# A change to a kernel

A Trainium2 kernel in raw Bass. Each change is traced through the code before it is run; then its result is given, and at the end why.

## The inputs

From the reference program:

~~~python
kernel_name = 'mk_sandwich_d1_jaxref_r2_dba93c'
_drawn_inputs = setup_inputs
def setup_inputs(seed: int=0):
    np.random.seed(seed)
    _w = jnp.asarray
    def _L0_attn_setup():
        import math
        import jax, jax.numpy as jnp
        import numpy as np
        B, S, D, H = (2, 1024, 512, 16)
        HD = D // H
        key = jax.random.key(seed)
        k1, k2, k3 = jax.random.split(key, 3)
        h = jax.random.normal(k1, (B, S, D), dtype=jnp.float32)
        Wqvk = jax.random.normal(k2, (D, 3 * D), dtype=jnp.float32) * (1.0 / math.sqrt(D))
        Wo = jax.random.normal(k3, (D, D), dtype=jnp.float32) * (1.0 / math.sqrt(D))
        return {'h': h, 'Wqvk': Wqvk, 'Wo': Wo}
    _L0_attn_in = _L0_attn_setup()
    def _L0_ffn_setup():
        import jax, jax.numpy as jnp
        import numpy as np
        B, S, D_MODEL, D_FF = (4, 1024, 512, 2048)
        def _quantum_transform(hidden, theta, w_real, w_imag):
            imag = w_imag * jnp.sin(theta + hidden * 0.1)
            quantum_phase = jnp.cos(theta) * w_real + jnp.sin(theta) * w_imag
            return hidden + quantum_phase * imag * 0.1
        key = jax.random.key(seed)
        ks = jax.random.split(key, 8)
        return {'x': jax.random.normal(ks[0], (B, S, D_MODEL), dtype=jnp.float32), 'W1': jax.random.normal(ks[1], (D_MODEL, D_FF), dtype=jnp.float32) * (1.0 / np.sqrt(D_MODEL)), 'b1': jnp.zeros((D_FF,), dtype=jnp.float32), 'quantum_phases': jax.random.normal(ks[2], (D_FF,), dtype=jnp.float32) * (2.0 * np.pi), 'quantum_weights_real': jax.random.normal(ks[3], (D_FF,), dtype=jnp.float32) * 0.1, 'quantum_weights_imag': jax.random.normal(ks[4], (D_FF,), dtype=jnp.float32) * 0.1, 'W2': jax.random.normal(ks[5], (D_FF, D_MODEL), dtype=jnp.float32) * (1.0 / np.sqrt(D_FF)), 'b2': jnp.zeros((D_MODEL,), dtype=jnp.float32)}
    _L0_ffn_in = _L0_ffn_setup()
    _d = {'L0_attn_h': _L0_attn_in['h'], 'L0_attn_Wqvk': _L0_attn_in['Wqvk'], 'L0_attn_Wo': _L0_attn_in['Wo'], 'L0_ffn_W1': _L0_ffn_in['W1'], 'L0_ffn_b1': _L0_ffn_in['b1'], 'L0_ffn_quantum_phases': _L0_ffn_in['quantum_phases'], 'L0_ffn_quantum_weights_real': _L0_ffn_in['quantum_weights_real'], 'L0_ffn_quantum_weights_imag': _L0_ffn_in['quantum_weights_imag'], 'L0_ffn_W2': _L0_ffn_in['W2'], 'L0_ffn_b2': _L0_ffn_in['b2']}
    _x0 = _d['L0_attn_h']
    _d['L0_attn_h'] = jax.random.normal(jax.random.fold_in(jax.random.key(seed), 1), (8, 1024, 512), dtype=_x0.dtype)
    del _x0
    return _d
def setup_inputs(seed=0):
    import zlib
    import numpy as np
    out = dict(_drawn_inputs(seed))
    spreads = {'L0_ffn_b1': (0.0, 0.1), 'L0_ffn_b2': (0.0, 0.1)}
    factors = {'L0_ffn_quantum_phases': 8.0,
     'L0_ffn_quantum_weights_real': 39.4,
     'L0_ffn_quantum_weights_imag': 8.0}
    for name, (base, spread) in spreads.items():
        noise = np.random.default_rng([zlib.crc32(name.encode()), seed]).standard_normal(out[name].shape)
        drawn = base * np.exp(spread * noise) if base else spread * noise
        out[name] = jnp.asarray(drawn.astype(out[name].dtype))
    for name, factor in factors.items():
        out[name] = (out[name] * factor).astype(out[name].dtype)
    return out
~~~

## The kernel

This version passes the check below. Parts that the changes do not touch are left out, as marked.

~~~python
import math
from contextlib import ExitStack
import concourse.bass as bass
from concourse import mybir
F32 = mybir.dt.float32
F32R = mybir.dt.float32r
BF16 = mybir.dt.bfloat16
F16 = mybir.dt.float16
I32 = mybir.dt.int32
ALU = mybir.AluOpType
ACT = mybir.ActivationFunctionType
AX_X = mybir.AxisListType.X
# ... lines 13 to 21 left out
HPG = P // HD
# ... lines 23 to 43 left out
def identity_matrix(pool, tile, sem, before=0):
# ... lines 45 to 48 left out
def qkv_phase(nc, x, w_qvk, q_pow2, q_scale, qk_parts, v_parts):
# ... lines 50 to 56 left out
    with ctx:
# ... lines 58 to 93 left out
        with nc.Block() as block:
# ... lines 95 to 143 left out
            def _(dve):
                steps = [0]
                def then(ins):
                    steps[0] += 1
                    ins.then_inc(vec_step, 1)
                    dve.wait_ge(vec_step, steps[0])
# ... lines 150 to 159 left out
                def ln_apply(n, e):
                    dve.wait_ge(rstd_done, n + 1)
                    for t in range(TPC):
                        last = dve.tensor_scalar(xin[:, e, t, :], xin[:, e, t, :], mv[:, e, t, 0:1],
                                                 rstd[:, e, t:t + 1], ALU.subtract, ALU.mult)
                    last.then_inc(normed, 1)
                def transposed_lo(n, e, k):
                    dve.wait_ge(tr_hi, KT * n + k + 1)
                    dve.scalar_tensor_tensor(xT[:, e, 1, k, :], pt[:, k % 2, :], XS, xT[:, e, 0, k, :], ALU.mult,
                                             ALU.subtract).then_inc(tr_lo, 1)
                def chunk(i, e, last):
# ... lines 171 to 173 left out
                    for kind, m in SCHED:
# ... lines 175 to 179 left out
                        if m < QK:
                            dve.scalar_tensor_tensor(stage[:, m % STAGE, 1], pm[:, m % BANKS, :], QS,
                                                     stage[:, m % STAGE, 0], ALU.mult, ALU.subtract
                                                     ).then_inc(out_lo, 1)
                        else:
                            t = m - QK
                            dve.scalar_tensor_tensor(vstage[:, t, :, 1, 0:HD],
                                                     pm[:, m % BANKS, :].rearrange("p (h f) -> p h f", f=HD), QS,
                                                     vstage[:, t, :, 0, 0:HD], ALU.mult, ALU.subtract
# ... lines 189 to 199 left out
                for k in range(KT):
                    dve.wait_ge(w_hi, k + 1)
                    dve.scalar_tensor_tensor(w[:, 1, k, :], raw[:, k, :], q_scale, w[:, 0, k, :], ALU.mult,
                                             ALU.subtract).then_inc(w_lo, 1)
# ... lines 204 to 236 left out
                    act.activation(w[:, 0, k, :], raw[:, k, :], ACT.Identity, scale=q_scale).then_inc(w_hi, 1)
                    if k + 2 < KT:
                        transposed_hi(0, 0, k + 2)
                with act.Fori(0, BATCH - 1) as i:
                    for e in range(2):
                        chunk(i, e, False)
                for e in range(2):
                    chunk(BATCH - 1, e, e == 1)
            @block.tensor
            def _(pe):
                def transposes(n, e, k, first=False):
                    if not (first and k < 2):
                        pe.wait_ge(tr_lo, KT * n + k - 1)
                    if k == 0:
                        pe.wait_ge(normed, n + 1)
                    for t in range(TPC):
                        last = pe.transpose(pt[:, k % 2, t * P:(t + 1) * P], xin[:, e, t, k * P:(k + 1) * P], ident[:, :])
                    last.then_inc(tr_done, 1)
                def output(n, e, m):
                    pe.wait_ge(out_lo, MM * n + m - BANKS + 1 + MM)
                    if m == 0:
                        pe.wait_ge(tr_lo, KT * n + KT)
                    terms = [(k, a, b) for k in range(KT) for a, b in PASSES]
                    for j, (k, a, b) in enumerate(terms):
                        if m < QK:
                            col = m * P if m < GROUPS else 2 * D + (m - GROUPS) * P
                            lhs, rhs = w[:, a, k, col:col + P], xT[:, e, b, k, :]
                        else:
                            lhs, rhs = xT[:, e, b, k, (m - QK) * P:(m - QK + 1) * P], w[:, a, k, D:2 * D]
                        last = pe.matmul(pm[:, m % BANKS, :], lhs, rhs, start=(j == 0), stop=(j == len(terms) - 1))
                    last.then_inc(mm_done, 1)
                def chunk(i, e, last):
                    n = 2 * i + e
                    for kind, m in SCHED:
                        if kind == "mm":
                            output(n, e, m)
                        elif not last:
                            transposes(n + 1, 1 - e, m)
                pe.wait_ge(const, 4)
                for k in range(2):
                    transposes(0, 0, k, first=True)
                pe.wait_ge(vec_step, KT + 1)
                pe.wait_ge(const, 5)
                pe.transpose(pm[0:1, 0, 0:P], top[:, :], ident[:, :]).then_inc(top_turned, 1)
                pe.wait_ge(vec_step, KT + 2)
                pe.matmul(pm[:, 1, 0:2], ones[:, :], top_row[:, :].to_broadcast([1, 2]), start=True, stop=True
                          ).then_inc(top_spread, 1)
                for k in range(2, KT):
                    transposes(0, 0, k, first=True)
                pe.wait_ge(const, 7)
                pe.wait_ge(w_lo, KT)
                with pe.Fori(0, BATCH - 1) as i:
                    for e in range(2):
                        chunk(i, e, False)
                for e in range(2):
                    chunk(BATCH - 1, e, e == 1)
QT = SEQ // P
QC = 256
TQ = QC // P
# ... lines 296 to 301 stand in the diff
    out = []
    for i in range(QT):
        for half in range(i // TPC + 1):
            n = min((i + 1) * P - half * CH, CH)
            per = CH // n
            out += [(i, half, list(range(h, h + per)), n) for h in range(0, HPG, per)]
    return out
LAG = 6
TURN_AT = [k + LAG + 2 for k in LAST_OF_C]
PIECES = score_pieces()
PIECES_AT = dict(enumerate((3, 3, 3, 2, 2, 2, 1, 2, 2, 3, 2, 2, 2, 2, 2, 3, 2)))
MAX_AT = 17
V_FREE_AT = LAG + 1
Q_FREE_AT = LAST_OF_C[CH // QC - 1] + 1
K_FREE_AT = max(k for k, (_c, j) in enumerate(STEPS) if j < TPC) + 1
WO_AT = list(range(10, 10 + 4 * QT, 4))
WO_AT_LAST = [10, 13, 16, 19, 22, 25, 28, 31]
WO_SMALL, WO_NORM, WO_OUT, WO_STORE = 1, 1, 2, 3
TAIL = WO_AT_LAST[-1] + WO_STORE + 1 - NS
assert sum(PIECES_AT.values()) == len(PIECES)
FIRST_OF_SECOND = next(m for m, (i, _half, _heads, _n) in enumerate(PIECES) if i >= TPC)
class Stage:
    def __init__(self, before, this, after):
        self.before, self.this, self.after = before, this, after
        self.wo_at = (WO_AT if after else WO_AT_LAST, WO_AT if this else WO_AT_LAST)
        self.slots = [(u, k) for u in range(UNITS if this else 1) for k in range(NS if this else TAIL)]
        self.work = self.shared_work()
    def earlier(self, u, k, lag):
        s = u * NS + k - lag
        if s < 0:
            return (s // NS, s % NS) if self.before else None
        return (s // NS, s % NS) if self.this else None
    def tiles(self, u, k, lag):
        s = u * NS + k - lag
        for m, (this, before) in enumerate(zip(*self.wo_at)):
            if s == this + (UNITS - 1) * NS and self.this:
                yield 0, m
            if s == before - NS and self.before:
                yield -1, m
    def shared_work(self):
        out = []
        for u, k in self.slots:
            if self.this and (u < UNITS - 1 or self.after):
                n = sum(PIECES_AT.get(kk, 0) for kk in range(k))
                out += [(u, k, "piece", u + 1, m) for m in range(n, n + PIECES_AT.get(k, 0))]
                if k == MAX_AT:
                    out.append((u, k, "max", u + 1, 0))
            for c, at in enumerate(TURN_AT):
                e = self.earlier(u, k, at)
                if e and e[1] == 0:
                    out.append((u, k, "turn", e[0], c))
        return out
    def at(self, u, k):
        return [(n, what, unit, m) for n, (uu, kk, what, unit, m) in enumerate(self.work) if (uu, kk) == (u, k)]
FIRST, MIDDLE, LAST, DRAIN = Stage(False, True, True), Stage(True, True, True), Stage(True, True, False), \
    Stage(True, False, False)
AHEAD = [("piece", m) for m in range(len(PIECES))] + [("max", 0)]
def work_before(i, stage):
    if stage is FIRST:
        return len(AHEAD)
    n = len(AHEAD) + len(FIRST.work) - len(MIDDLE.work)
    if stage is DRAIN:
        n += len(LAST.work) - len(MIDDLE.work)
    return n + len(MIDDLE.work) * i
assert len(MIDDLE.work) % 2 == 0
def wait(engine, sem, count):
    if not (isinstance(count, int) and count <= 0):
        engine.wait_ge(sem, count)
def attention_phase(nc, x, w_o, q_pow2, q_scale, qk_parts, v_parts, x1):
# ... lines 371 to 377 stand in the diff
    with ctx:
        def sb(name, shape, dt=F32):
            return ctx.enter_context(nc.sbuf_tensor("a_" + name, shape, dt))
        def ps(name, shape):
            return ctx.enter_context(nc.psum_tensor("a_" + name, shape, F32))
        def sem(name):
            return ctx.enter_context(nc.semaphore("a_" + name))
        wo = sb("wo", [P, 2, KT, D], F16)
        raw = sb("raw", [P, KT, D])
        amax = sb("amax", [P, KT])
        top, o_pow2, o_scale, exp_scale = (sb(n, [P, 1]) for n in ("top", "o_pow2", "o_scale", "exp_scale"))
        top_row, ones = sb("top_row", [1, 1]), sb("ones", [1, P])
        qp = [sb(f"qp{b}", [KM, HPG, SEQ], F16) for b in range(2)]
        kp = [sb(f"kp{b}", [KM, HPG, SEQ], F16) for b in range(2)]
        vt = sb("vt", [P, 2, QT, HPG * VH], F16)
        prob = sb("prob", [P, PR, HPG, QC])
        prob_hi = sb("prob_hi", [P, HR, HPG, QC], F16)
        prob_lo = sb("prob_lo", [P, HR, HPG, QC], F16)
        lift = sb("lift", [P, 1])
        ident = sb("ident", [P, P])
        identb, mask_q, mask_k = (sb(n, [P, P], BF16) for n in ("identb", "mask_q", "mask_k"))
        mx = sb("mx", [P, HPG, QT])
        mx2 = sb("mx2", [P, HPG, QT - TPC, 2])
        nm = sb("nm", [HPG * QT, 2, P], F16)
        rden = sb("rden", [P, TQ, HPG])
        o = sb("o", [P, 2, TQ, P])
        oT = sb("oT", [P, 2, GROUPS, SEQ], F16)
        stats = sb("stats", [P, YR, 6])
        seen = sb("seen", [P, 1])
        mv = sb("mv", [P, YR, 2])
        small = sb("small", [P, YR, 3])
        half = sb("half", [P, 1])
        eps = sb("eps", [P, 1])
        y = sb("y", [P, YR, D])
        xr = sb("xr", [P, 2, D])
        pw = ps("pw", [P, 2, CH])
        pst = ps("pst", [P, 2, HPG, QC])
        acc = ps("acc", [P, CH])
        pwo = ps("pwo", [P, D])
        w_loaded = [sem(f"w_loaded{n}") for n in range(KT)]
        w_hi, vec_step = sem("w_hi"), sem("vec_step")
        top_turned, top_spread = sem("top_turned"), sem("top_spread")
        const = sem("const")
        qk_loaded = [[sem(f"qk_loaded{b}{c}") for c in range(CPB)] for b in range(2)]
        v_loaded = [sem(f"v_loaded{b}") for b in range(2)]
        work_done, released = sem("work_done"), sem("released")
        max_ready, nm_hi, nm_stored = sem("max_ready"), sem("nm_hi"), sem("nm_stored")
        st_done, exp_done, hi_done = sem("st_done"), sem("exp_done"), sem("hi_done")
        lo_done, pv_done = sem("lo_done"), sem("pv_done")
        rden_done, o_done, oT_hi = sem("rden_done"), sem("o_done"), sem("oT_hi")
        stats_done, mv_done, small_done = sem("stats_done"), sem("mv_done"), sem("small_done")
        xr_loaded = [sem(f"xr_loaded{b}") for b in range(2)]
        wo_done, x_shifted, y_done = sem("wo_done"), sem("x_shifted"), sem("y_done")
        y_stored = [sem(f"y_stored{b}") for b in range(YR)]
        x_v = x.rearrange("b (t p) d -> b t p d", p=P)
        def load_qk(sp, i, u, c, q):
            i, g, b = i + u // UNITS, u % UNITS, u % 2
            m = g if q else GROUPS + g
            for term, part in enumerate((0, 1, 0) if q else (0, 0, 1)):
# ... lines 437 to 439 left out
        def load_v(sp, i, u):
            i, g, b = i + u // UNITS, u % UNITS, u % 2
# ... lines 442 to 445 left out
        with nc.Block() as wblock:
# ... lines 447 to 457 left out
                    sp.dma_start(raw[:, k, :], w_o[k * P:(k + 1) * P, :]).then_inc(w_loaded[k], 16)
                first_units(sp)
            @wblock.tensor
            def _(pe):
                pe.wait_ge(const, 9)
                pe.wait_ge(vec_step, KT + 1)
                pe.transpose(pw[0:1, 0, 0:P], top[:, :], ident[:, :]).then_inc(top_turned, 1)
                pe.wait_ge(vec_step, KT + 2)
                pe.matmul(pw[:, 1, 0:2], ones[:, :], top_row[:, :].to_broadcast([1, 2]), start=True, stop=True
                          ).then_inc(top_spread, 1)
            @wblock.vector
            def _(dve):
                steps = [0]
                def then(ins):
                    steps[0] += 1
                    ins.then_inc(vec_step, 1)
                    dve.wait_ge(vec_step, steps[0])
                for k in range(KT):
                    dve.wait_ge(w_loaded[k], 16)
                    then(dve.tensor_reduce(amax[:, k:k + 1], raw[:, k, :], AX_X, ALU.max, apply_absolute_value=True))
                power_of_two_steps(dve, then, amax[:, :], top[:, :], (top_turned, 1), pw[0:1, 0, 0:P], top_row[:, :],
                                   (top_spread, 1), pw[:, 1, 0:1], o_pow2[:, :], o_scale[:, :])
                then(dve.tensor_scalar(exp_scale[:, :], q_pow2, 1 / QS / XS, None, ALU.mult))
                then(dve.tensor_tensor(exp_scale[:, :], exp_scale[:, :], exp_scale[:, :], ALU.mult))
                then(dve.tensor_scalar(exp_scale[:, :], exp_scale[:, :], SCALE, None, ALU.mult))
                dve.wait_ge(const, 9)
                then(dve.tensor_scalar(o_pow2[:, :], o_scale[:, :], QS * XS, None, ALU.mult))
                then(dve.tensor_tensor(o_pow2[:, :], o_pow2[:, :], q_scale, ALU.mult))
                then(dve.tensor_tensor(o_pow2[:, :], o_pow2[:, :], o_pow2[:, :], ALU.mult))
                then(dve.tensor_tensor(eps[:, :], eps[:, :], o_pow2[:, :], ALU.mult))
                for k in range(KT):
                    dve.wait_ge(w_hi, k + 1)
                    dve.scalar_tensor_tensor(wo[:, 1, k, :], raw[:, k, :], o_scale[:, :], wo[:, 0, k, :], ALU.mult,
                                             ALU.subtract)
            @wblock.scalar
            def _(act):
                act.wait_ge(vec_step, KT + 6)
                for k in range(KT):
                    act.activation(wo[:, 0, k, :], raw[:, k, :], ACT.Identity, scale=o_scale[:, :]).then_inc(w_hi, 1)
            @wblock.gpsimd
            def _(pool):
                identity_matrix(pool, ident[:, :], const)
                pool.memset(identb[:, :], 0.0).then_inc(const, 1)
                pool.memset(mask_q[:, :], 0.0).then_inc(const, 1)
                pool.memset(mask_k[:, :], 0.0).then_inc(const, 1)
                pool.memset(half[:, :], -0.5)
                pool.memset(eps[:, :], EPS).then_inc(const, 1)
                pool.memset(ones[:, :], 1.0)
                pool.memset(lift[:, :], LIFT).then_inc(const, 1)
                for b in range(2):
                    pool.wait_ge(const, 7 + b)
                    pool.memset(kp[b][KQ:KM, :, :], MS).then_inc(const, 1)
                pool.wait_ge(const, 9)
                pool.affine_select(out=identb[:, :], in_=identb[:, :], compare_op=ALU.not_equal, fill=1.0, base=0,
                                   pattern=[[-1, P]], channel_multiplier=1)
                pool.affine_select(out=mask_q[:, :], in_=mask_q[:, :], compare_op=ALU.is_ge, fill=MASKED, base=0,
                                   pattern=[[-1, P]], channel_multiplier=1)
                pool.affine_select(out=mask_k[:, :], in_=mask_k[:, :], compare_op=ALU.is_ge, fill=MASKED, base=0,
                                   pattern=[[1, P]], channel_multiplier=-1)
        with nc.Block() as block:
# ... lines 518 to 523 stand in the diff
                    run(i, MIDDLE)
                run(BATCH - 1, LAST)
                run(BATCH, DRAIN)
            @block.sync
            def _(sp):
                x1_v = x1.rearrange("b (t p) d -> b t p d", p=P)
                def store_max(b):
                    for part in range(2):
                        sp.dma_start(qp[b][KQ + part:KQ + part + 1, :, :], nm[:, part, :]
                                     ).then_inc(nm_stored, 16)
                def run(i, stage):
                    for u, k in stage.slots:
                        v = UNITS * i + u
                        if k == 0 and stage.this and (u < UNITS - 1 or stage.after) and not (stage is FIRST and u == 0):
                            sp.wait_ge(st_done, NS * v)
                            load_qk(sp, i, u + 1, 1, True)
                            load_qk(sp, i, u + 1, 1, False)
                        if k == V_FREE_AT and stage.this and (u < UNITS - 1 or stage.after) and \
                                not (stage is FIRST and u == 0):
                            sp.wait_ge(pv_done, NS * v)
                            load_v(sp, i, u + 1)
                        if k == Q_FREE_AT and stage.this and (u < UNITS - 2 or stage.after):
                            sp.wait_ge(st_done, NS * v + Q_FREE_AT)
                            load_qk(sp, i, u + 2, 0, True)
                        if k == K_FREE_AT and stage.this and (u < UNITS - 2 or stage.after):
                            sp.wait_ge(st_done, NS * v + K_FREE_AT)
                            load_qk(sp, i, u + 2, 0, False)
                        for b, t in stage.tiles(u, k, WO_STORE):
                            sp.wait_ge(y_done, QT * (i + b) + t + 1)
                            sp.dma_start(x1_v[i + b + 2, t], y[:, t % YR, :]).then_inc(y_stored[t % YR], 16)
                            if t + 2 < QT:
                                load_x(sp, i + b, t + 2)
                            elif stage is not DRAIN:
                                load_x(sp, i + b + 1, t + 2 - QT)
                        if k == MAX_AT:
                            for at, what, unit, _m in stage.at(u, k):
                                if what == "max":
                                    sp.wait_ge(released, work_before(i, stage) + at + 1)
                                    store_max(unit % 2)
                sp.wait_ge(released, len(AHEAD))
                store_max(0)
                run_all(sp, run)
                for s in y_stored:
                    sp.wait_ge(s, 16 * BATCH * QT // YR)
            @block.tensor
            def _(pe):
                def piece(b, bank, m):
                    i, half_, heads, n = PIECES[m]
                    diagonal = half_ == i // TPC
                    for s, h in enumerate(heads):
                        last = pe.matmul(pw[:, bank, s * n:(s + 1) * n], qp[b][0:KQ, h, i * P:(i + 1) * P],
                                         kp[b][0:KQ, h, half_ * CH:half_ * CH + n], start=(s == 0), stop=not diagonal,
                                         skip_group_check=True)
                    if diagonal:
                        for s in range(len(heads)):
                            last = pe.matmul(pw[:, bank, (s + 1) * n - P:(s + 1) * n], identb[:, :], mask_q[:, :],
                                             start=False, stop=True, skip_group_check=True)
                    return last
                def shared(i, at, before, what, unit, m, stage):
                    bank = ((before if isinstance(before, int) else work_before(0, stage)) + at) % 2
                    wait(pe, released, before + at - 1)
                    if what == "piece":
                        b = unit % 2
                        if m in (0, FIRST_OF_SECOND):
                            pe.wait_ge(qk_loaded[b][int(m > 0)], 96 * (2 * i + unit // 2 + 1))
                        last = piece(b, bank, m)
                    elif what == "max":
                        pe.wait_ge(max_ready, UNITS * i + unit + 1)
                        last = pe.transpose(pw[0:HPG * QT, bank, 0:P], mx[:, :, :].rearrange("p h i -> p (h i)"),
                                            ident[:, :])
                    else:
                        pe.wait_ge(o_done, NC * (UNITS * i + unit) + m + 1)
                        for t in range(TQ):
                            last = pe.transpose(pw[:, bank, t * P:(t + 1) * P], o[:, m % 2, t, :], ident[:, :])
                    last.then_inc(work_done, 1)
                def project(i, before, b, t, stage):
                    n = QT * (i + b) + t
                    wait(pe, y_done, n)
                    if t % TQ == 0:
                        turn = next((n for n, it in enumerate(stage.work)
                                     if it[2:] == ("turn", UNITS * b + UNITS - 1, t // TQ)), -1)
                        pe.wait_ge(released, before + turn + 1)
                    terms = [(g, a, w) for g in range(GROUPS) for w, a in PASSES]
                    for j, (g, a, w) in enumerate(terms):
                        last = pe.matmul(pwo[:, :], oT[:, a, g, t * P:(t + 1) * P], wo[:, w, g, :], start=(j == 0),
                                         stop=(j == len(terms) - 1))
                    last.then_inc(wo_done, 1)
                def scores(i, u, k, heads):
                    c, j = STEPS[k]
                    b, slot, v, off = u % 2, k % 2, UNITS * i + u, first_query(k)
                    if heads[0] == 0:
                        if k == 0:
                            pe.wait_ge(nm_stored, 32 * v + 32)
                        wait(pe, exp_done, NS * v + k - 1)
                    diagonal = j >= TQ * c
                    for h in heads:
                        last = pe.matmul(pst[:, slot, h, off:QC], kp[b][:, h, j * P:(j + 1) * P],
                                         qp[b][:, h, c * QC + off:(c + 1) * QC], start=(h == heads[0]),
                                         stop=not diagonal, skip_group_check=True)
                    if diagonal:
                        for h in heads:
                            last = pe.matmul(pst[:, slot, h, off:off + P], identb[:, :], mask_k[:, :],
                                             start=False, stop=True, skip_group_check=True)
                    if heads[-1] == HPG - 1:
                        last.then_inc(st_done, 1)
                def weigh(i, u, k, t):
                    c, j = STEPS[k]
                    b, v = u % 2, UNITS * i + u
                    first = first_query(k) // P
# ... lines 633 to 639 stand in the diff
                        wait(pe, o_done, NC * v + c)
                    for h in range(HPG):
                        for part, low in ((prob_hi, 0), (prob_hi, VF), (prob_lo, 0)):
                            col = h * VH + low
                            last = pe.matmul(acc[:, (t * HPG + h) * VF:(t * HPG + h + 1) * VF],
                                             part[:, k % HR, h, t * P:(t + 1) * P], vt[:, b, j, col:col + VF],
                                             start=(j == 0 and t == 0 and h == 0 and part is prob_hi and not low),
                                             stop=(j == TQ * c + t and part is prob_lo), skip_group_check=True)
                    if t == TQ - 1:
                        last.then_inc(pv_done, 1)
                PARTS = 2 + TQ
                def run(i, stage):
                    before = work_before(i, stage)
                    for u, k in stage.slots:
                        e = stage.earlier(u, k, LAG)
                        items = stage.at(u, k)
                        for part in range(PARTS):
                            if part < 2 and stage.this:
                                scores(i, u, k, range(part * HPG // 2, (part + 1) * HPG // 2))
                            if part >= 2 and e:
                                weigh(i, *e, part - 2)
                            for at, what, unit, m in (items[part:part + 1] if part < PARTS - 1 else items[part:]):
                                shared(i, at, before, what, unit, m, stage)
                        for b, t in stage.tiles(u, k, 0):
                            project(i, before, b, t, stage)
                for at, (what, m) in enumerate(AHEAD):
                    shared(0, at, 0, what, 0, m, None)
                run_all(pe, run)
            @block.scalar
# ... lines 669 to 684 stand in the diff
                    act.activation(xr[:, t % 2, :], xr[:, t % 2, :], ACT.Identity, bias=small[:, t % YR, 2:3],
                                   scale=-1.0).then_inc(x_shifted, 1)
                def run(i, stage):
                    for u, k in stage.slots:
                        if stage.this:
                            exponentials(i, u, k)
                        e = stage.earlier(u, k, 1)
                        if e:
                            high(i, *e)
                        for b, t in stage.tiles(u, k, WO_NORM):
                            shift_x(i + b, t)
                run_all(act, run)
            @block.vector
            def _(dve):
                def maxima(i, at, before, what, unit, m, bank):
                    dve.wait_ge(work_done, before + at + 1)
                    if what == "piece":
                        qt, half_, heads, n = PIECES[m]
                        hh = slice(heads[0], heads[-1] + 1)
                        out = mx[:, hh, qt] if qt < TPC else mx2[:, hh, qt - TPC, half_]
                        src = pw[:, bank, 0:n * len(heads)].rearrange("p (h n) -> p h n", n=n)
                        dve.tensor_reduce(out, src, AX_X, ALU.max).then_inc(released, 1)
                        if m == len(PIECES) - 1:
                            dve.wait_ge(released, before + at + 1)
                            dve.tensor_reduce(mx[:, :, TPC:QT], mx2[:, :, :, :], AX_X, ALU.max).then_inc(max_ready, 1)
                    else:
                        v = UNITS * i + unit
                        wait(dve, nm_stored, 32 * v)
                        src = pw[0:HPG * QT, bank, 0:P]
                        dve.tensor_scalar(nm[:, 0, :], src, -1 / MS, None, ALU.mult).then_inc(nm_hi, 1)
                        dve.wait_ge(nm_hi, v + 1)
                        dve.scalar_tensor_tensor(nm[:, 1, :], src, -1 / MS, nm[:, 0, :], ALU.mult,
                                                 ALU.subtract).then_inc(released, 1)
                def normalise(i, u, c):
                    n = NC * (UNITS * i + u) + c
                    sums = acc[:, 0:TQ * HPG * VF].rearrange("p (t h f) -> p t h f", t=TQ, f=VF)
                    dve.wait_ge(pv_done, NS * (UNITS * i + u) + LAST_OF_C[c] + 1)
                    dve.reciprocal(rden[:, :, :], sums[:, :, :, HD]).then_inc(rden_done, 1)
                    dve.wait_ge(rden_done, n + 1)
                    dve.tensor_tensor(o[:, c % 2].rearrange("p t (h f) -> p t h f", f=HD), sums[:, :, :, 0:HD],
                                      rden[:, :, :].unsqueeze(3).to_broadcast([P, TQ, HPG, HD]), ALU.mult
                                      ).then_inc(o_done, 1)
                def turned(i, u, c, at, before, bank):
                    cols = slice(c * QC, (c + 1) * QC)
                    dve.wait_ge(work_done, before + at + 1)
                    dve.tensor_copy(oT[:, 0, u % UNITS, cols], pw[:, bank, 0:QC]).then_inc(oT_hi, 1)
                    dve.wait_ge(oT_hi, NC * (UNITS * i + u) + c + 1)
                    dve.tensor_tensor(oT[:, 1, u % UNITS, cols], pw[:, bank, 0:QC],
                                      oT[:, 0, u % UNITS, cols], ALU.subtract).then_inc(released, 1)
                def wo_stats(i, t):
                    s, n = t % YR, QT * i + t
                    dve.wait_ge(wo_done, n + 1)
                    dve.bn_stats(stats[:, s, :], pwo[:, :]).then_inc(stats_done, 1)
                    dve.wait_ge(stats_done, n + 1)
                    dve.tensor_copy(seen[:, :], stats[:, s, 0:1])
                    dve.bn_aggr(mv[:, s, :], stats[:, s, :]).then_inc(mv_done, 1)
                def wo_out(i, t):
                    s, n = t % YR, QT * i + t
                    dve.wait_ge(x_shifted, n + 1)
                    wait(dve, y_stored[s], 16 * (QT // YR * i + t // YR))
                    dve.scalar_tensor_tensor(y[:, s, :], pwo[:, :], small[:, s, 1:2], xr[:, t % 2, :], ALU.mult,
                                             ALU.subtract
                                             ).then_inc(y_done, 1)
                def shared(i, at, before, what, unit, m, stage):
                    bank = ((before if isinstance(before, int) else work_before(0, stage)) + at) % 2
                    if what == "turn":
                        turned(i, unit, m, at, before, bank)
                    else:
                        maxima(i, at, before, what, unit, m, bank)
                def run(i, stage):
                    before = work_before(i, stage)
                    for u, k in stage.slots:
                        for b, t in stage.tiles(u, k, WO_OUT):
                            wo_out(i + b, t)
                        for at, what, unit, m in stage.at(u, k):
                            shared(i, at, before, what, unit, m, stage)
                        e = stage.earlier(u, k, LAG)
                        if e and e[1] in LAST_OF_C:
                            normalise(i, e[0], STEPS[e[1]][0])
                        for b, t in stage.tiles(u, k, 0):
                            wo_stats(i + b, t)
                for at, (what, m) in enumerate(AHEAD):
                    shared(0, at, 0, what, 0, m, None)
                run_all(dve, run)
# ... lines 769 to 778 stand in the diff
                    pool.tensor_tensor(small[:, s, 0:1], mv[:, s, 1:2], eps[:, :], ALU.add).then_inc(small_done, 1)
                    pool.wait_ge(small_done, 3 * n + 1)
                    pool.tensor_tensor(small[:, s, 1:2], small[:, s, 0:1], half[:, :], ALU.pow).then_inc(small_done, 1)
                    pool.wait_ge(small_done, 3 * n + 2)
                    pool.tensor_tensor(small[:, s, 2:3], mv[:, s, 0:1], small[:, s, 1:2], ALU.mult
                                       ).then_inc(small_done, 1)
                def run(i, stage):
                    for u, k in stage.slots:
                        e = stage.earlier(u, k, 1)
                        if e:
                            low(i, *e)
                        for b, t in stage.tiles(u, k, WO_SMALL):
                            wo_small(i + b, t)
                run_all(pool, run)
def ffn_phase(nc, x1, w1, b1, phases, w_real, w_imag, w2, b2, out):
    TWO_PI = 2 * math.pi
    TURN = 6.283185
    PI_IN = 3.1415925
    SLOPE = 0.1
    ROUND = 1.5 * 2 ** 23
    C1 = 201 / 32
    C2 = round((TWO_PI - C1) * 2 ** 20) / 2 ** 20
    C3 = TWO_PI - C1 - C2
    NF = FF // P
    HB = 3
    AR = 2
    ROOM = 1 / 256
    LAG = 2
    TOP = (23, 34)
    SCALED = (28, 39)
    READ_AT, POST_AT = 2, (3, 5)
    STATS_AT, APPLY_AT = 7, 9
    TR_AT = {11: 0, 12: 1, 13: 2, 14: 3}
    ctx = ExitStack()
    with ctx:
        def sb(name, shape, dt=F32):
            return ctx.enter_context(nc.sbuf_tensor("f_" + name, shape, dt))
        def sem(name):
            return ctx.enter_context(nc.semaphore("f_" + name))
        w1s = sb("w1", [P, 2, KT, FF], F16)
        w2s = sb("w2", [P, 2, NF, D], F16)
        raw = sb("raw", [P, 8, FF])
        xT = sb("xT", [P, 2, 2, KT, CH], F16)
        xin = sb("x", [P, 2, TPC, D])
        work = sb("work", [P, TPC, D])
        act_r = sb("act", [P, AR, 2, CH], F16)
        hidden_work = sb("hidden_work", [P, 4, CH])
        arg = hidden_work[:, 0:2]
        whole = hidden_work[:, 2:4]
        b2s = sb("b2", [P, D])
        ident = sb("ident", [P, P])
        ones = sb("ones", [1, P])
        vec_rows = sb("vec_rows", [4 * NF, P])
        vec = sb("vec", [P, 4, NF])
        tmp = sb("tmp", [P, 12, NF])
        coef = sb("coef", [P, NF])
        turn0 = sb("turn0", [P, NF])
        amax = sb("amax", [P, 2, 6])
        top = sb("top", [P, 2])
# ... lines 838 to 850 left out
        py = ctx.enter_context(nc.psum_tensor("f_py", [P, TPC, D], F32))
# ... lines 852 to 869 left out
        def freed_at(n, f):
            back = {0: -3, 1: 0, 2: -1, NF - 1: NF - 2}.get(f, f - HB + 1)
            return (max(NF * n + back, 0) if isinstance(n, int) else NF * n + back) + START
# ... lines 873 to 876 left out
        with nc.Block() as block:
# ... lines 878 to 923 left out
            def _(dve):
# ... lines 925 to 933 left out
                def scale(number, which, dst, src, done):
                    dve.wait_ge(rstd_done, number + 1)
                    for t in range(TPC):
                        last = dve.tensor_scalar(dst[:, t, :], src[:, t, :], mv[:, which, t, 0:1],
                                                 rstd[:, which, t:t + 1], ALU.subtract, ALU.mult)
                    last.then_inc(done, 1)
                def transposed_lo(n, e, k):
                    dve.wait_ge(tr_hi, KT * n + k + 1)
                    dve.scalar_tensor_tensor(xT[:, e, 1, k, :], pt[:, :], XS, xT[:, e, 0, k, :], ALU.mult, ALU.subtract
                                             ).then_inc(tr_lo, 1)
                def post_read(n):
                    dve.wait_ge(tr_done, KT * min(n + 2, NCH) if isinstance(n, int) else KT * (n + 2))
# ... lines 946 to 955 left out
                def activate_lo(F, s, r):
                    dve.wait_ge(act_hi, F + 1)
                    dve.tensor_tensor(act_r[:, r, 1, :], arg[:, s, :], act_r[:, r, 0, :], ALU.subtract
                                      ).then_inc(act_lo, 1)
                def chunk(i, e, first, last):
                    n = 2 * i + e
                    number = 2 * n
                    for f in range(NF):
                        F = NF * n + f
                        s = f % 2
                        if f == READ_AT and not first:
# ... lines 967 to 971 left out
                        dve.tensor_tensor(whole[:, s, :], arg[:, s, :], whole[:, s, :], ALU.subtract
                                          ).then_inc(frac_done, 1)
                        if f >= 1 or not first:
                            activate_lo(F - 1, 1 - s, (f - 1) % AR)
                        if first and f < KT:
# ... lines 977 to 980 left out
                        if f == POST_AT[0] and not first:
                            post_stats(n - 1, number)
                        if f == POST_AT[1] and not first:
# ... lines 984 to 987 left out
                        if f == APPLY_AT and not last:
                            if not first:
# ... lines 990 to 993 left out
                steps = [0]
                def then(ins):
                    steps[0] += 1
                    ins.then_inc(vec_step, 1)
                    dve.wait_ge(vec_step, steps[0])
# ... lines 999 to 1006 left out
                def weight_lo(n):
                    dve.wait_ge(w_hi, n + 1)
                    dve.scalar_tensor_tensor(piece(n, 1), raw[:, n, :], scale_w[:, n // KT:n // KT + 1], piece(n, 0),
                                             ALU.mult, ALU.subtract).then_inc(w_lo, 1)
# ... lines 1011 to 1076 left out
            def _(act):
# ... lines 1078 to 1080 left out
                def activate(n, f, F, s, r):
# ... lines 1082 to 1091 left out
                    act.activation(act_r[:, r, 0, :], arg[:, s, :], ACT.Copy).then_inc(act_hi, 1)
                def chunk(i, e, first, last):
                    n = 2 * i + e
                    for f in range(NF):
# ... lines 1096 to 1098 left out
                        if f >= 2 or not first:
# ... lines 1100 to 1104 left out
                        elif not first:
# ... lines 1106 to 1133 left out
            def _(pe):
                def transposes(n, e, k, first=False):
                    if not (first and k == 0):
# ... lines 1137 to 1163 left out
                def chunk(i, e, first, last):
                    n = 2 * i + e
                    for f in range(NF):
# ... lines 1167 to 1169 left out
                        if f >= LAG:
                            if first and f - LAG < KT:
                                pe.wait_ge(w_lo, KT + f - LAG + 1)
                            output(n, f - LAG)
                        elif not first:
# ... lines 1175 to 1186 left out
                for k in range(KT):
                    transposes(0, 0, k, first=True)
# ... lines 1189 to 1229 left out
~~~

## The check

Each version is built for the chip and then run in the instruction-level simulator with its race detector on. The run must end, and the outputs must be finite and agree with the reference within bounds. A version can fail by a data race, a semaphore race, a deadlock, NaN or inf, wrong values, a read of memory that it has not written, or a refusal by the build. The simulator fills memory that was never written with NaN and refuses most reads of bytes that still belong to an earlier tile. The race detector takes semaphore waits and drains, with what follows from them, as order. Queue order serves between TensorE's matmuls and transposes, except in the row-tile case below; on another engine it does not order a compute instruction's write after an earlier compute instruction's read, whatever the distance. It also counts as data races, when nothing orders them, two engines on one PSUM bank and 32-partition quadrant, reads included; two matmuls from different row tiles of one tiling mode into one bank and quadrant; and two Pool instructions in which different Q7 cores both read or both write the same 16 partitions, the cores being counted from each operand's start partition. A wait on an engine's compute instruction covers its earlier compute instructions. Most reads of SBUF or PSUM bytes last written under another tensor's name are refused, padding included.

## Change 1, to the kernel above

~~~diff
--- before.py
+++ after.py
@@ -296,6 +296,8 @@
 NC = SEQ // QC
 STEPS = [(c, j) for c in range(NC) for j in range(TQ * (c + 1))]
 NS = len(STEPS)
+SPLIT_OF = [sum(1 for cc, jj in STEPS[:k] if jj >= TQ * cc or jj % 2) for k in range(NS)]
+SPLITS = SPLIT_OF[-1] + 1
 LAST_OF_C = [max(k for k, (c, _j) in enumerate(STEPS) if c == cc) for cc in range(NC)]
 UNITS = GROUPS
 def score_pieces():
@@ -371,7 +373,7 @@
     SCALE = 1.0 / math.sqrt(D)
     KQ = 3 * HD
     KM = KQ + 2
-    PR, HR, YR = 5, 10, 4
+    PR, HR, YR = 6, 10, 4
     LIFT = 8 * math.log(2)
     MS = 2.0 ** 14
     ctx = ExitStack()
@@ -518,6 +520,11 @@
             def first_query(k):
                 c, j = STEPS[k]
                 return P * max(0, j - TQ * c)
+            def halves_at(k):
+                c, j = STEPS[k]
+                if j >= TQ * c:
+                    return 1
+                return 2 * (j % 2)
             def run_all(engine, run):
                 run(0, FIRST)
                 with engine.Fori(1, BATCH - 1) as i:
@@ -633,7 +640,7 @@
                     if t < first:
                         return
                     if t == first:
-                        pe.wait_ge(lo_done, NS * v + k + 1)
+                        pe.wait_ge(lo_done, SPLITS * v + SPLIT_OF[k] + 1)
                         if k == 0:
                             pe.wait_ge(v_loaded[b], 16 * (2 * i + u // 2 + 1))
                     if j == 0 and t == 0:
@@ -669,16 +676,21 @@
             def _(act):
                 def exponentials(i, u, k):
                     v, off = UNITS * i + u, first_query(k)
-                    wait(act, lo_done, NS * v + k - PR + 1)
+                    old = v * NS + k - PR
+                    wait(act, lo_done, old // NS * SPLITS + SPLIT_OF[old % NS] + 1 if isinstance(v, int) else
+                         (v + (k - PR) // NS) * SPLITS + SPLIT_OF[(k - PR) % NS] + 1)
                     act.wait_ge(st_done, NS * v + k + 1)
                     act.activation(prob[:, k % PR, :, off:QC], pst[:, k % 2, :, off:QC], ACT.Exp, scale=exp_scale[:, :],
                                    bias=lift[:, :]).then_inc(exp_done, 1)
                 def high(i, u, k):
-                    v, off = UNITS * i + u, first_query(k)
+                    v, off, steps = UNITS * i + u, first_query(k), halves_at(k)
+                    if not steps:
+                        return
+                    first = k - steps + 1
                     act.wait_ge(exp_done, NS * v + k + 1)
                     wait(act, pv_done, NS * v + k - HR + 1)
-                    act.activation(prob_hi[:, k % HR, :, off:QC], prob[:, k % PR, :, off:QC], ACT.Copy
-                                   ).then_inc(hi_done, 1)
+                    act.activation(prob_hi[:, first % HR:first % HR + steps, :, off:QC],
+                                   prob[:, first % PR:first % PR + steps, :, off:QC], ACT.Copy).then_inc(hi_done, 1)
                 def shift_x(i, t):
                     act.wait_ge(small_done, 3 * (QT * i + t) + 3)
                     act.wait_ge(xr_loaded[t % 2], 16 * (QT // 2 * i + t // 2 + 1))
@@ -769,10 +781,15 @@
             @block.gpsimd
             def _(pool):
                 def low(i, u, k):
-                    v, off = UNITS * i + u, first_query(k)
-                    pool.wait_ge(hi_done, NS * v + k + 1)
-                    pool.tensor_tensor(prob_lo[:, k % HR, :, off:QC], prob[:, k % PR, :, off:QC],
-                                       prob_hi[:, k % HR, :, off:QC], ALU.subtract).then_inc(lo_done, 1)
+                    v, off, steps = UNITS * i + u, first_query(k), halves_at(k)
+                    if not steps:
+                        return
+                    first = k - steps + 1
+                    pool.wait_ge(hi_done, SPLITS * v + SPLIT_OF[k] + 1)
+                    pool.tensor_tensor(prob_lo[:, first % HR:first % HR + steps, :, off:QC],
+                                       prob[:, first % PR:first % PR + steps, :, off:QC],
+                                       prob_hi[:, first % HR:first % HR + steps, :, off:QC], ALU.subtract
+                                       ).then_inc(lo_done, 1)
                 def wo_small(i, t):
                     n, s = QT * i + t, t % YR
                     pool.wait_ge(mv_done, n + 1)
~~~

### Trace

1. The hunks.
- Constants: `SPLIT_OF`, `SPLITS`, counts of split steps over `STEPS`.
- `PR` goes from 5 to 6: one more slot in `prob` (SBUF, fp32).
- `halves_at(k)`: 1 on a diagonal step, else 0 for even j and 2 for odd j.
- `weigh` (PE): the `lo_done` count becomes `SPLITS * v + SPLIT_OF[k] + 1`.
- `exponentials` (ACT): the `lo_done` wait is rebuilt on `old`; the slot stays `k % PR`. `high` (ACT) copies one or two slots of `prob` into `prob_hi`, with one `hi_done` increment.
- `low` (Pool): one or two slots of `prob` and `prob_hi` into `prob_lo`, with one `lo_done` increment.

2. Constants by hand. NC = 1024/256 = 4 and TQ = 2, so c = 0..3 has 2, 4, 6, 8 steps and NS = 20. Diagonal steps are k = 0, 1, 4, 5, 10, 11, 18, 19. Pairs are (2,3), (6,7), (8,9), (12,13), (14,15), (16,17). That is 8 + 6 = 14 splits. `SPLIT_OF` is 0,1,2,2,3,4,5,5,6,6,7,8,9,9,10,10,11,11,12,13, and `SPLITS` = 13 + 1 = 14. Both members of a pair carry the index of the pair's split, so index + 1 is the count after it. The predicate in `SPLIT_OF` (diagonal, or odd j) matches the nonzero cases of `halves_at`.

3. Do two-slot slices wrap? Firsts are 2, 6, 8, 12, 14, 16. Modulo 6: 2, 0, 2, 0, 2, 4. Modulo 10: 2, 6, 8, 2, 4, 6. Every slice ends at or below 6 and 10. Pairs are off the diagonal, so `off` is 0 for both members, and the operands are [128, 2, 4, 256], SBUF only, on ACT and Pool. No PSUM operand reaches Pool. The slices stay in bounds.

4. Does `high` wait for what it reads and overwrites? For pair (2,3) it runs at k = 3 and waits `exp_done` NS*v + 4, which covers step 2 as an earlier ACT instruction. `pv_done` NS*v + k - HR + 1 uses the later k, so it covers both old `prob_hi` slots. 20 is a multiple of HR = 10, so `k % HR` continues evenly across units. The same `pv_done`, followed by `hi_done`, orders Pool's write of `prob_lo`. These close.

5. Counts in `low` and `weigh`. Pair (2,3), v = 0: `hi_done` becomes 3 after splits 0, 1, 2, and `SPLIT_OF[3] + 1` = 3. PE's `weigh` of k = 2 and of k = 3 both wait `lo_done` >= 3, when the pair is done. Unit 1, k = 0 waits 14 + 0 + 1 = 15. Last step 19: 14v + 14. The counts agree.

6. `exponentials` wait arithmetic. v = 0, k = 0: old = -6, -6 // 20 = -1, so -14 + `SPLIT_OF[14]` + 1 = -3, skipped by `wait`. k = 5: old = -1 gives -14 + 13 + 1 = 0, skipped. k = 6 gives 1, meaning split 0. The symbolic form with (k - PR) // NS = -1 for k < 6 gives the same count. So the wait names the step six earlier in the global step number s = 20v + k. A step that opens a pair is split one slot later than before, at about slot k + 2, and the write six slots on leaves room; no waiting cycle appears.

7. Is the step six earlier really the last user of the slot? The slot is `prob[:, k % PR, ...]` with k counted within the unit, restarting at 0. With PR = 5, 20 % 5 = 0 and the ring ran on across units. With PR = 6, 20 % 6 = 2. At the start of unit v+1:
- k = 0 writes slot 0. Its last user is k = 18 of unit v (18 % 6 = 0), two steps back. The wait covers k = 14.
- k = 1 writes slot 1, last used by k = 19. The wait covers k = 15.
- k = 2 to 5 write slots 2 to 5, last used by 14 to 17; the waits cover 16 to 19, enough.

So k = 0 waits for `lo_done` of 14v + 11, while the `low` that reads slot 0 for step 18 is split 12, count 14v + 13.

8. Do the bytes overlap? Step 18 is c = 3, j = 6, with `off` = 128 * max(0, 6 - 6) = 0: `low(18)` reads all 256 columns of slot 0. Step 0 of the next unit has `off` = 0 and writes all of them. Step 19 and step 1 both use columns 128 to 255 of slot 1. The overlap is complete.

9. Could another wait order the write after Pool's read? FIRST stage, v = 0 into v = 1, k = 0:
- ACT waits `st_done` >= 21. PE's `scores` for it waits `exp_done` >= 19 (step 18's exponential) and `nm_stored`. PE's latest `weigh` before that is step 13 of unit 0 (LAG = 6), with `lo_done` 10. None reaches split 12 of Pool.
- `nm_stored` for unit 1 follows the maxima at k = 17, which depend on DVE and PE work, not on `low(18)`.
- `high(18)` on ACT is issued in slot 19 and waits only `exp_done` and `pv_done` 9. Pool's `low(18)` waits on its `hi_done`; nothing on ACT waits back for it.
- `shift_x` waits `small_done`, from Pool, which would cover an earlier `low`. In FIRST `before` is False, and this batch's tiles begin at s = 70, so at u = 0 no `shift_x` runs. Where a tile does fall at k = 19 (u = 3 of FIRST and MIDDLE, or u = 0 of MIDDLE and LAST), `wo_small` follows `low(18)` and hides the k = 0 case; the u = 0 to 1 crossing in FIRST has no such cover.

Nothing printed orders ACT's exponential after Pool's read.

10. ACT against itself: `high(18)` reads slot 0 and the exponential of the next unit's step 0 is issued right after in ACT's queue. The check does not take queue order as ordering a write after an earlier read there, and the missing `lo_done` was the route back through `hi_done`. A second race at the same spot.

11. Space: `prob` grows by 4 * 256 * 4 = 4096 bytes per partition, to 24 KiB. The large buffers shown come to roughly 150 to 160 KiB against about 208 KiB usable, as the Trainium skill's SBUF page gives it; VH is in left-out lines but `vt` is small. Space is not at risk.

12. Weighing. The split counts, pair slices and PE waits hold. The ring of six slots does not divide the 20 steps of a unit, so the `lo_done` wait in `exponentials` names the wrong earlier step for k = 0 and k = 1. The unordered accesses exist on every schedule, first at unit 0 into unit 1 of the first batch. Wrong values would need the exponential to overtake Pool, which is only possible; the race is certain. Forecast: the detector reports a data race on `prob`, between ACT's exponential and the read by Pool's `low` or ACT's own `high`.

Verdict before the run: it fails with a data race (chance of passing: 4 in 100).

### Result

The version failed with a data race.

~~~text
RaceCondition: Single-core race (core 0)
WRITE(a_prob) without proper synchronization with prior op READ(a_prob) which is Activation instruction #297, but this WRITE is only synchronized with Activation instructions through #294.
Prior Instruction I-12384 : ACT Activation wait:S[a_pv_done]>=9 out=[dt.float16@a_prob_hi_set+8192:[[10240, 128], [1, 1024]]] in=[dt.float32@a_prob_set:[[6144, 128], [1, 1024]], 0, 1, 0] func=ActivationFunctionType.Copy  update:S[a_hi_done]++1
Current Instruction I-12387 : ACT Activation wait:S[a_st_done]>=21 out=[dt.float32@a_prob_set:[[6144, 128], [1, 1024]]] in=[dt.float32@a_pst_set:[[2048, 128], [1, 1024]], dt.float32@a_lift_set:[[1, 128], [1, 1]], dt.float32@a_exp_scale_set:[[1, 128], [1, 1]], 0] func=ActivationFunctionType.Exp  update:S[a_exp_done]++1
~~~

## Trying a fix

Steps 7 and 10 found it: I-12387, with `a_st_done` >= 21, is unit 1's k = 0 exponential writing slot 0; I-12384, with `a_pv_done` >= 9, is `high(18)`, ACT #297, reading it. Synchronization ends at #294. The wait must name the slot's real last user.

~~~diff
--- before.py
+++ after.py
@@ -677,7 +677,6 @@
                 def exponentials(i, u, k):
                     v, off = UNITS * i + u, first_query(k)
-                    old = v * NS + k - PR
-                    wait(act, lo_done, old // NS * SPLITS + SPLIT_OF[old % NS] + 1 if isinstance(v, int) else
-                         (v + (k - PR) // NS) * SPLITS + SPLIT_OF[(k - PR) % NS] + 1)
+                    user = k - PR if k >= PR else max(kk for kk in range(NS) if kk % PR == k) - NS
+                    wait(act, lo_done, (v + user // NS) * SPLITS + SPLIT_OF[user % NS] + 1)
                     act.wait_ge(st_done, NS * v + k + 1)
                     act.activation(prob[:, k % PR, :, off:QC], pst[:, k % 2, :, off:QC], ACT.Exp, scale=exp_scale[:, :],
~~~

Steps 0 to 5 now name steps 18, 19, 14, 15, 16 and 17 of the preceding unit. Steps 0 and 1 wait for 14v - 1 and 14v, covering Pool's reads and, through `hi_done`, ACT's. Unit 0 gives counts of at most zero, so those waits are skipped. The later waits risk a cycle, but `high(18)` and `high(19)` are issued before the exponentials that need them. Space is unchanged; a hidden second fault is the remaining risk. Chance of passing: 91 in 100.

The patched version passed the check.

The run confirms that naming the slot's last user removes the race, that the check finds no second fault and that the waits close no cycle; the patched version was not run on a chip. The patch cures the fault for the check and keeps the six slots. Steps 0 and 1 of a unit now wait for splits only two steps back. `prob_hi` and `prob_lo` need no mending, since 20 % 10 = 0.

## Why change 1 failed

The rule comes from the check: on ACT, queue order does not order a write after an earlier read. The write needs a wait from which the end of the last read of its slot follows.

Before the change, 20 % 5 = 0, so five steps back was that last user across units as well. The wait on `low`'s count protected the slot, and `low`'s own `hi_done` wait put `high` before it. With six slots, 20 % 6 = 2, so the wait at k = 0 names step 14 of the preceding unit, while the last user of slot 0 is step 18.

On a chip. This kernel was not run on a chip.

The trace in hindsight. Step 7 decided it, with the 13 needed against the 11 waited for. Step 10 named the pair that the message reports, and step 9 picked the crossing, unit 0 into unit 1 of FIRST; the result settles both.

Step 9 also named Pool's read in `low(18)` against the same exponential. The failing run stopped at the ACT pair, so that pair was not reported; by the code it is unordered too, and the patched version orders it. The k = 1 case, slot 1 after step 19, was likewise not reported and is likewise ordered now.

Step 11 rested on the left-out VH, and step 9's 70 on the left-out GROUPS.

To carry over, for the check. When the depth of a ring changes and its slot is an index that restarts each unit, check that the depth divides the steps per unit, or that a wait before the reuse covers the slot's last user across the restart.
